# A change to a kernel

A Trainium2 kernel in raw Bass. Each change is traced through the code before it is run; then its result is given, and at the end why.

## The inputs

From the reference program:

~~~python
kernel_name = 'mk_prb_d2_jaxref_r8_a19ec6'
~~~

The reference program's inputs, by name, type and shape:

~~~text
L0_attn_qz: float32 [8, 512, 128]
L0_attn_ternary_factor_u: float32 [1024, 128]
L0_attn_ternary_factor_v: float32 [1024, 128]
L0_ffn_Wr: float32 [8, 128]
L0_ffn_Wqkv: float32 [8, 128, 384]
L0_ffn_Wo: float32 [8, 128, 128]
L1_attn_Wq: float32 [128, 64]
L1_attn_Wk: float32 [128, 64]
L1_attn_Wv: float32 [128, 64]
L1_attn_Wo: float32 [64, 128]
L1_attn_UL0: float32 [4, 4]
L1_attn_UL1: float32 [8, 8]
L1_attn_UL2: float32 [16, 8]
L1_attn_UL3: float32 [32, 8]
L1_attn_VR0: float32 [4, 4]
L1_attn_VR1: float32 [8, 8]
L1_attn_VR2: float32 [16, 8]
L1_attn_VR3: float32 [32, 8]
L1_attn_UR0: float32 [4, 4]
L1_attn_UR1: float32 [8, 8]
L1_attn_UR2: float32 [16, 8]
L1_attn_UR3: float32 [32, 8]
L1_attn_VL0: float32 [4, 4]
L1_attn_VL1: float32 [8, 8]
L1_attn_VL2: float32 [16, 8]
L1_attn_VL3: float32 [32, 8]
L1_ffn_w_gate: int32 [384, 128]
L1_ffn_w_up: int32 [384, 128]
L1_ffn_w_down: int32 [128, 384]
~~~

## The kernel

This version passes the check below. Parts that the changes do not touch are left out, as marked.

~~~python
from contextlib import ExitStack
import concourse.bass as bass
import numpy as np
from concourse import mybir
F32 = mybir.dt.float32
F32R = mybir.dt.float32r
I32 = mybir.dt.int32
ALU = mybir.AluOpType
ACT = mybir.ActivationFunctionType
AX = mybir.AxisListType
P = 128
B, T, D = 8, 512, 128
TB = T // P
EPS = 1e-5
C, R = 16, 64
PAIRS = C // 2
FACTOR_SCALE = 0.03125
E, KSEL = 8, 64
NROT = 64
EW = 3 * P + 2 * NROT + P
MASKED = -3.0e38
NPICK = 2 + 2 * E
DH, LEAF = 64, 4
LEVELS = [(4, 4, 8), (8, 8, 4), (16, 8, 2), (32, 8, 1)]
NF = 7
ROUNDS = 6
HIDDEN = 384
HC = HIDDEN // P
W_SCALE = 1.0 / 127.0
UNITS = 2 * TB
F_BANKS = 3
TH_SLOTS = 4
L1_STEPS = [("back", 0), ("norm", 0), ("k", 0), ("q", 0), ("v", 0)]
for _f in range(NF):
    L1_STEPS += [("B", _f), ("A", _f), ("C", _f)] + ([("D", _f)] if _f >= 2 else [])
for _h in range(HC):
    L1_STEPS += [("gate", _h), ("up", _h)]
L1_STEPS += [("den", 0), ("down", 0)]
NL = len(L1_STEPS)
STEP_AT = {s: n for n, s in enumerate(L1_STEPS)}
BY_ACT = ("norm", "v", "B")
N_ACT = sum(kind in BY_ACT for kind, _ in L1_STEPS)
N_DVE = NL - N_ACT
def emptied_before(step):
    own = step[0] in BY_ACT
    return sum((kind in BY_ACT) == own for kind, _ in L1_STEPS[:STEP_AT[step] + 1])
L1_STATS_SLOT, L1_ROWS_SLOT = 3, 5
L1_SLOTS = [2, 7, 8, 10, 13] + [n for n in range(15, 8 * 8) if n % 8 not in (3, 4)]
def round_of(kind, f):
    if f < 2:
        return 0, f
    return f - 1, 0 if kind == "C" else 1
def prep_index(g, k):
    return k - 1 if isinstance(g, int) and g < 0 else g * 5 + 3 + k
def build(nc, io):
    ctx = ExitStack()
    with ctx:
        def sb(name, shape, dt=F32):
            return ctx.enter_context(nc.sbuf_tensor(name, shape, dt))
        def sem(name):
            return ctx.enter_context(nc.semaphore(name))
        bank = [ctx.enter_context(nc.psum_tensor(f"bank{n}", [P, 512], F32)) for n in range(8)]
# ... lines 63 to 75 left out
        NA, NB_, ND = NF * P, NF * P, (NF - 2) * P
        e_str = sb("e_str", [P, NA + NB_ + ND], F32R)
        e_swp = sb("e_swp", [P, NA + NB_ + ND], F32R)
        E_AT = {"A": 0, "B": NA, "C": NA, "D": NA + NB_ - 2 * P}
        u_stk, v_stk, v_swp = (sb(n, [P, 2, 2, T], F32R) for n in ("u_stk", "v_stk", "v_swp"))
# ... lines 81 to 83 left out
        mr_s = sb("mr_s", [P, 2, 2, TB])
        mv1, ve1, rstd1 = sb("mv1", [P, B, TB, 2]), sb("ve1", [P, B, TB]), sb("rstd1", [P, B, TB])
        powc = sb("powc", [P, 1])
        sel_r = sb("sel_r", [P, TB, E * KSEL], F32R)
# ... lines 88 to 91 left out
        def view(a, shape):
            if len(shape) == 2:
                return a.rearrange("p (a b) -> p a b", a=shape[0])
            if len(shape) == 3:
                return a.rearrange("p (a b c) -> p a b c", a=shape[0], b=shape[1])
            return a
        ARENA, UPPER = 14848, 6924
        arena = sb("arena", [P, ARENA])
        early = ExitStack()
        def sb_early(name, shape):
            return early.enter_context(nc.sbuf_tensor(name, shape, F32))
# ... lines 103 to 107 left out
        def take(*shape):
            n = int(np.prod(shape))
            at[0] += n
            assert at[0] <= ARENA, at[0]
            return view(arena[:, at[0] - n:at[0]], shape)
        def take_upper(*shape):
            n = int(np.prod(shape))
            at_upper[0] += n
            assert at_upper[0] <= UPPER, at_upper[0]
            return view(upper[:, at_upper[0] - n:at_upper[0]], shape)
# ... lines 118 to 120 left out
        rvT = take(2, TB, E * B)
        rk_s = take(2, TB, E)
        iota1 = take(KSEL)
        tokens = take(T)
# ... lines 125 to 138 left out
        lg = take_upper(T)
        xn_g = take_upper(2, TB, D)
        stats1 = take_upper(B, TB, 6)
        table = take_upper(TB, P)
# ... lines 143 to 172 left out
        X_PARTS = 4
        X_PART = B // X_PARTS
# ... lines 175 to 179 left out
        s_stats, s_rstd = sem("stats_ready"), sem("rstd_ready")
        s_xn, s_xT, s_xnT = sem("xn_ready"), sem("xn_transposed"), sem("xn1T_ready")
        s_lg, s_lgc, s_lgd = sem("logits_done"), sem("logits_copied"), sem("logits_moved")
        s_ex, s_tk, s_tkT, s_rv = sem("router_exp"), sem("topk_done"), sem("topk_transposed"), sem("ranks_ready")
# ... lines 184 to 188 left out
        s_ymv = [sem("expert_y_moved0"), sem("expert_y_moved1")]
        s_xg, s_xgh = sem("gather_rows_ready"), sem("gather_rows_high_ready")
        s_qk_hi, s_xgs = sem("qk_passed_rows"), sem("picked_copied")
        s_selw, s_scat, s_ffn = (sem(n) for n in ("selT_ready", "scattered", "ffn_added"))
        s_chain = sem("dve_chain")
        s_prep_full, s_prep_free = sem("prep_bank_full"), sem("prep_bank_free")
        s_us, s_vs_rdy = sem("u_stack_ready"), sem("v_stack_ready")
        s_f, s_th, s_out, s_oe = sem("scores_full"), sem("tanh_done"), sem("unit_done"), sem("o_evacuated")
        s_oh, s_ol = sem("o_high_ready"), sem("o_low_ready")
        s_lf, s_la, s_ld = sem("l1_bank_full"), sem("l1_emptied_by_act"), sem("l1_emptied_by_dve")
        def wait_emptied(engine, step, L):
            if step[0] in BY_ACT:
                engine.wait_ge(s_la, L * N_ACT + emptied_before(step))
            else:
                engine.wait_ge(s_ld, L * N_DVE + emptied_before(step))
        s_stats2, s_rstd2, s_xn2 = sem("l1_stats"), sem("l1_rstd"), sem("l1_xn")
        s_min, s_exp, s_stk, s_tanh = sem("l1_min"), sem("l1_exp"), sem("l1_stack"), sem("l1_tanh")
        s_y, s_ysb, s_yo, s_yfree = sem("l1_y"), sem("l1_y_copied"), sem("l1_y_out"), sem("l1_y_bank_free")
        s_st = sem("stored")
        first_consts = [(ident, io["ident"]), (wr_w, io["wrT"])]
        consts = [(uT_w, io["uT"]), (vT_w, io["vT"]),
                  (u_w[:].rearrange("p (j d) -> p j d", j=PAIRS), io["u"].rearrange("(j p) d -> p j d", p=P)),
                  (v_w[:].rearrange("p (j d) -> p j d", j=PAIRS), io["v"].rearrange("(j p) d -> p j d", p=P)),
                  (kk_w, io["wk2"]), (qq_w, io["wq2"]), (vv_w, io["wv2"]), (wo2, io["wo2"]),
                  (top_w, io["top"]), (bot_w, io["bot"]), (zsel, io["zsel"])]
        phase_consts = [(table, io["table"].rearrange("(k p) c -> p k c", p=P)),
                        (causal, io["causal"]), (iota1, io["iota1"]),
                        (tokens, io["tokens"]), (token_at, io["token_at"])]
        wi_v = wi.rearrange("p (a b) -> p a b", a=3)
        def pairs(fori, body, tail=0):
            for n in range(2):
                body(n, n)
            fori(1, (B - tail) // 2, lambda m: [body(m * 2 + par, par) for par in range(2)])
            for n in range(B - tail, B):
                body(n, n % 2)
        def lagged(fori, first, second):
            def both(n, par):
                first(n + 1, 1 - par)
                second(n, par)
            first(0, 0)
            for n in range(2):
                both(n, n)
            fori(1, B // 2 - 1, lambda m: [both(m * 2 + par, par) for par in range(2)])
            both(B - 2, 0)
            second(B - 1, 1)
        def fori_of(engine):
            def fori(lo, hi, body):
                with engine.Fori(lo, hi) as m:
                    body(m)
            return fori
        def later(n):
            return not (isinstance(n, int) and n < 2)
        def after_first(n):
            return not (isinstance(n, int) and n < 1)
        block = ctx.enter_context(nc.Block())
        @block.sync
        def _(sp):
            for h in range(X_PARTS):
                part = slice(h * X_PART, (h + 1) * X_PART)
                sp.dma_start(x_all[:, part], io["x"][part].rearrange("b (k p) d -> p b k d", p=P)).then_inc(s_x[h], 16)
                if h == 0:
                    for dst, src in first_consts:
                        sp.dma_start(dst[:], src).then_inc(s_first, 16)
            for dst, src in consts + phase_consts:
                sp.dma_start(dst[:], src).then_inc(s_const, 16)
            for par in range(2):
                sp.dma_start(we[:, par], io["we"][par, :, 0:EW - P]).then_inc(s_we[par], 16)
                sp.dma_start(wo_e[:, par], io["we"][par, :, EW - P:EW]).then_inc(s_wo[par], 16)
            sp.wait_ge(s_lgc, B)
            sp.dma_start(lg[0:E * B].rearrange("q t -> q t"), lg8[0:E].rearrange("e b t -> e b t")).then_inc(s_lgd, 16)
            def load_qkv(n, par):
                sp.wait_ge(s_vd, n + 1)
                sp.dma_start(we[:, par], io["we"][n + 2, :, 0:EW - P]).then_inc(s_we[par], 16)
            def load_wo(n, par):
                sp.wait_ge(s_yd, n + 1)
                sp.dma_start(wo_e[:, par], io["we"][n + 2, :, EW - P:EW]).then_inc(s_wo[par], 16)
            sp.wait_ge(s_prep_w, 1)
            def move_rows(n, ep, par):
                sp.wait_ge(s_ys, n + 1)
                for half in range(2):
                    sp.dma_start(y_all[64 * par:64 * par + 64].rearrange("p (q r) e d -> p q r e d", r=2)[:, :, half, ep, :],
                                 y_s[64 * half:64 * half + 64, par]).then_inc(s_ymv[par], 16)
            load_qkv(0, 0)
            load_qkv(1, 1)
            with sp.Fori(0, E // 2 - 2) as m:
                for par in range(2):
                    n = m * 2 + par
                    load_wo(n, par)
                    move_rows(n, m, par)
                    load_qkv(n + 2, par)
            for par in range(2):
                load_wo(E - 4 + par, par)
                move_rows(E - 4 + par, E // 2 - 2, par)
            for par in range(2):
                move_rows(E - 2 + par, E // 2 - 1, par)
            with sp.Fori(0, B) as n:
                sp.wait_ge(s_ld, n * N_DVE + N_DVE)
                sp.dma_start(io["out"][n].rearrange("(k p) d -> p k d", p=P), x_all[:, n]).then_inc(s_st, 16)
            sp.wait_ge(s_st, 16 * B)
        @block.gpsimd
        def _(pool):
            pool.memset(powc[:], -0.5).then_inc(s_powc, 1)
            pool.memset(ones[:], 1.0).then_inc(s_ones, 1)
            pool.memset(xn1T[:, B, :], 0.0).then_inc(s_ones, 1)
            pool.dma_start(e_raw[:, 0:NA + NB_ + ND], io["e"]).then_inc(s_stage, 16)
            pool.dma_start(wi_v[:], io["wi"]).then_inc(s_stage, 16)
            pool.wait_ge(s_powc, 1)
            for h in range(X_PARTS):
                part = slice(h * X_PART, (h + 1) * X_PART)
                pool.wait_ge(s_stats, h + 1)
                pool.tensor_tensor(rstd1[:, part], ve1[:, part], powc[:].unsqueeze(2).broadcast_to([P, X_PART, TB]), ALU.pow)\
                    .then_inc(s_rstd, 1)
            pool.wait_ge(s_stage, 32)
            pool.tensor_copy(e_str[:], e_raw[:]).then_inc(s_hi, 1)
            pool.wait_ge(s_hi, 1)
            pool.tensor_scalar(wg[:], wi_v[:, 0], W_SCALE, None, ALU.mult)
            pool.tensor_scalar(wu[:], wi_v[:, 1], W_SCALE, None, ALU.mult)
            pool.tensor_scalar(wd[:], wi_v[:, 2].rearrange("p (h d) -> p h d", h=HC), W_SCALE, None, ALU.mult).then_inc(s_hi, 1)
            pool.wait_ge(s_hi, 2)
            pool.tensor_copy(e_swp[64:128, :], e_raw[64:128, :]).then_inc(s_hi, 1)
            pool.wait_ge(s_hi, 3)
            pool.tensor_tensor(e_swp[0:64, :], e_raw[0:64, :], e_str[0:64, :], ALU.subtract).then_inc(s_hi, 1)
            pool.wait_ge(s_hi, 4)
            for lo, n in ((2 * P, NA), (NA + 2 * P, NA + NB_), (NA + NB_, NA + NB_ + ND)):
                ins = pool.tensor_tensor(e_str[64:128, lo:n], e_raw[64:128, lo:n], e_str[64:128, lo:n], ALU.subtract)
            ins.then_inc(s_prep_w, 1)
            pool.wait_ge(s_ymv[0], 16 * E)
            pool.wait_ge(s_ymv[1], 16 * E)
            done = 4
            for whole in ([(uT_w, uv_hl[0]), (vT_w, uv_hl[1]), (wg, gu_hl[0]), (wu, gu_hl[1])], [(u_w, w_hl[0]), (v_w, w_hl[1])]):
                if whole[0][0] is u_w:
                    pool.wait_ge(s_prep_full, 2)
                for w, parts in whole:
                    pool.tensor_copy(parts[:, 0], w[:]).then_inc(s_hi, 1)
                done += len(whole)
                pool.wait_ge(s_hi, done)
                for w, parts in whole:
                    pool.tensor_tensor(parts[:, 1], w[:], parts[:, 0], ALU.subtract).then_inc(s_parts, 1)
                pool.wait_ge(s_parts, 4)
            with pool.Fori(0, B) as n:
                pool.wait_ge(s_stats2, n + 1)
                pool.tensor_tensor(rstd_s[:], ve[:], powc[:].broadcast_to([P, TB]), ALU.pow).then_inc(s_rstd2, 1)
        @block.vector
        def _(dve):
            chain = [0, 0]
            def link(ins):
                ins.then_inc(s_chain, 1)
                chain[1] += 1
                dve.wait_ge(s_chain, chain[0] + chain[1])
            def carry():
                nc.vector.memset(idle[:], 0.0)
            def loop(lo, hi, links, body):
                first = chain[0] + chain[1]
                with dve.Fori(lo, hi) as n:
                    chain[0], chain[1] = (n - lo if lo else n) * links + first, 0
                    body(n)
                    assert chain[1] == links, chain
                chain[0], chain[1] = first + (hi - lo) * links, 0
            def variances(n, mv):
                carry()
                for k in range(TB):
                    ins = nc.vector.bn_stats(stats[:, k], x_all[:, n, k])
                link(ins)
                carry()
                for k in range(TB):
                    ins = nc.vector.bn_aggr(mv[:, k], stats[:, k])
                return ins
            def normalised(dst, n, mean, inv):
                for k in range(TB):
                    ins = nc.vector.tensor_scalar(dst[:, k], x_all[:, n, k], mean[:, k], inv[:, k],
                                                  ALU.subtract, ALU.mult)
                return ins
            def first_norm(n, par):
                nc.vector.tensor_copy(mr_s[:, par, 0], mv1[:, n, :, 0])
                link(nc.vector.tensor_copy(mr_s[:, par, 1], rstd1[:, n]))
                return normalised(xn_g[:, par], n, mr_s[:, par, 0].unsqueeze(2), mr_s[:, par, 1].unsqueeze(2))
            def part_statistics(h):
                part = slice(h * X_PART, (h + 1) * X_PART)
                dve.wait_ge(s_x[h], 16)
                for n in range(h * X_PART, (h + 1) * X_PART):
                    for k in range(TB):
                        ins = nc.vector.bn_stats(stats1[:, n, k], x_all[:, n, k])
                link(ins)
                for n in range(h * X_PART, (h + 1) * X_PART):
                    for k in range(TB):
                        ins = nc.vector.bn_aggr(mv1[:, n, k], stats1[:, n, k])
                link(ins)
                nc.vector.tensor_scalar(ve1[:, part], mv1[:, part, :, 1], EPS, None, ALU.add).then_inc(s_stats, 1)
            def part_rows(h):
                dve.wait_ge(s_rstd, h + 1)
                for n in range(h * X_PART, (h + 1) * X_PART):
                    if n >= 2:
                        dve.wait_ge(s_xT, n - 1)
                    normalised(xn_g[:, n % 2], n, mv1[:, n, :, 0:1], rstd1[:, n].unsqueeze(2)).then_inc(s_xn, 1)
            part_statistics(0)
            for h in range(1, X_PARTS):
                part_statistics(h)
                part_rows(h - 1)
            part_rows(X_PARTS - 1)
            def dve_fori(links):
                return lambda lo, hi, body: loop(lo, hi, links, body)
            dve.wait_ge(s_const, 16 * (len(consts) + len(phase_consts)))
            link(nc.vector.tensor_copy(table_hl[:, 0], table[:].rearrange("p k c -> p (k c)")))
            for par in range(2):
                nc.vector.tensor_copy(values_hl[par][:, :, 0:2], token_at.unsqueeze(2).broadcast_to([P, TB, 2]))
            nc.vector.tensor_tensor(table_hl[:, 1], table[:].rearrange("p k c -> p (k c)"), table_hl[:, 0], ALU.subtract)
            dve.wait_ge(s_ex, 1)
            link(nc.vector.tensor_scalar_add(tk_val, tk_work, 1.0))
            link(nc.vector.reciprocal(tk_val, tk_val))
            for n in range(KSEL // 8):
                left = tk_work if n else tk_val
                link(nc.vector.max(tk_m8, left))
                link(nc.vector.match_replace(tk_work, tk_m8, left, -1.0))
            link(nc.vector.tensor_tensor(tk_mask, tk_work, tk_val, ALU.is_lt))
            link(nc.vector.tensor_tensor_scan(tk_pos, ones[0:E * B, :], tk_mask, 0.0, ALU.mult, ALU.add))
            nc.vector.tensor_tensor(tk_rank, tk_pos, tk_mask, ALU.mult).then_inc(s_tk, 1)
            rank_of, value_of = (rvT[:, a].rearrange("p k (e b) -> p k e b", e=E) for a in range(2))
            dve.wait_ge(s_rv, 1)
            def gather(n, par):
                if later(n):
                    dve.wait_ge(s_gath, n - 1)
                nc.vector.tensor_copy(values_hl[par][:, :, 2:2 + E], value_of[:, :, :, n])
                nc.vector.tensor_copy(rk_s[:, par], rank_of[:, :, :, n])
                first_norm(n, par).then_inc(s_xg, 1)
                xn = xn_g[:, par].rearrange("p k d -> p (k d)")
                nc.vector.tensor_tensor(values_hl[par][:, :, 2 + E:], value_of[:, :, :, n], values_hl[par][:, :, 2:2 + E], ALU.subtract)
                for k in range(TB):
                    ins = nc.vector.tensor_tensor(sels[par][:, k].rearrange("p (e q) -> p e q", e=E),
                                                  rk_s[:, par, k].unsqueeze(2).broadcast_to([P, E, KSEL]),
                                                  iota1.unsqueeze(1).broadcast_to([P, E, KSEL]), ALU.is_equal)
                dve.wait_ge(s_xgh, n + 1)
                nc.vector.tensor_tensor(xn_hl[:, par, 1], xn, xn_hl[:, par, 0], ALU.subtract).then_inc(s_sel, 1)
            pairs(dve_fori(2), gather)
            dve.wait_ge(s_gx, B)
            def expert_rows(n, par, m):
                dve.wait_ge(s_yd, n + 1)
                if after_first(m):
                    dve.wait_ge(s_ymv[par], m * 32)
                nc.vector.tensor_tensor(y_s[:, par], bank[7][:].rearrange("p (a m) -> p a m", a=TB),
                                        rinv.unsqueeze(2).broadcast_to([P, TB, P]), ALU.mult).then_inc(s_ys, 1)
            def expert(n, par, m):
                cg = csg[0:64, n].rearrange("p b q -> p (b q)")
                sg = csg[64:128, n].rearrange("p b q -> p (b q)")
                dve.wait_ge(s_q3, n * 3 + 1)
                if after_first(n):
                    dve.wait_ge(s_sc, n)
                nc.vector.tensor_tensor(t2q[0:64], bank[2][0:64], sg, ALU.mult)
                nc.vector.tensor_tensor(t2k[0:64], bank[2][64:128], sg, ALU.mult)
                dve.wait_ge(s_q3, n * 3 + 2)
                nc.vector.tensor_tensor(qf[0:64], bank[0][0:64], cg, ALU.mult)
                dve.wait_ge(s_q3, n * 3 + 3)
                link(nc.vector.tensor_tensor(kf[0:64], bank[1][0:64], cg, ALU.mult))
                nc.vector.tensor_tensor(qf[0:64], qf[0:64], t2q[0:64], ALU.add)
                nc.vector.tensor_tensor(kf[0:64], kf[0:64], t2k[0:64], ALU.add).then_inc(s_rope, 1)
                if after_first(n):
                    dve.wait_ge(s_pexp, n)
                    link(nc.vector.reciprocal(rinv[:], rsum[:]))
                    dve.wait_ge(s_pt, n)
                dve.wait_ge(s_sc, n + 1)
                link(nc.vector.scalar_tensor_tensor(s1[:], bank[4][:].rearrange("p (a m) -> p a m", a=TB), float(P) ** -0.5,
                                                    causal.unsqueeze(1).broadcast_to([P, TB, P]), ALU.mult, ALU.add))
                link(nc.vector.tensor_reduce(nmax[:], s1[:], AX.X, ALU.max))
                nc.vector.tensor_scalar(nmax[:], nmax[:], -1.0, None, ALU.mult).then_inc(s_sm, 1)
                if after_first(n):
                    expert_rows(n - 1, 1 - par, m if par else m - 1)
            expert(0, 0, 0)
            expert(1, 1, 0)
            expert(2, 0, 1)
            expert(3, 1, 1)
            loop(2, E // 2, 8, lambda m: [expert(m * 2 + par, par, m) for par in range(2)])
            dve.wait_ge(s_pexp, E)
            dve.wait_ge(s_ys, E - 1)
            link(nc.vector.reciprocal(rinv[:], rsum[:]))
            expert_rows(E - 1, 1, E // 2 - 1)
            def split(raw, stk, par):
                nc.vector.tensor_copy(stk[0:64, par, 0], raw[0:64])
                link(nc.vector.tensor_copy(stk[64:128, par, 1], raw[64:128]))
                nc.vector.tensor_tensor(stk[64:128, par, 0], raw[0:64], stk[0:64, par, 0], ALU.subtract)
                return nc.vector.tensor_tensor(stk[0:64, par, 1], raw[64:128], stk[64:128, par, 1], ALU.subtract)
            def prep_u(g, q, par):
                dve.wait_ge(s_prep_free, prep_index(g, 1) + 1)
                if q is not None:
                    dve.wait_ge(s_f, (q - 1) * 16)
                split(u_raw, u_stk, par).then_inc(s_us, 1)
            def prep_v(g, par):
                dve.wait_ge(s_prep_free, prep_index(g, 2) + 1)
                link(split(v_raw, v_stk, par))
                nc.vector.tensor_copy(v_swp[0:64, par], v_stk[64:128, par])
                nc.vector.tensor_copy(v_swp[64:128, par], v_stk[0:64, par]).then_inc(s_vs_rdy, 1)
            def add_g(i, j):
                dve.wait_ge(s_prep_full, prep_index(i * PAIRS + j, 0) + 1)
                if j == 1:
                    ins = nc.vector.tensor_scalar(gT[:], prep_bank[:], 0.5 * FACTOR_SCALE ** 2, None, ALU.mult)
                else:
                    ins = nc.vector.scalar_tensor_tensor(gT[:], prep_bank[:], 0.5 * FACTOR_SCALE ** 2, gT[:], ALU.mult, ALU.add)
                ins.then_inc(s_prep_free, 1)
            def evac_o(g, j, o, some_before):
                dve.wait_ge(s_out, g * 8 + 4 * (o + 1))
                if some_before:
                    dve.wait_ge(s_ol, g * 2 - 1 + o)
                nc.vector.tensor_scalar(o_s[:, o], o_bank[o][:], sums[:, o, j % 2:j % 2 + 1], None, ALU.add)\
                  .then_inc(s_oe, 1)
            def parts_of_o(g, o, some_before):
                dve.wait_ge(s_oe, g * 2 + o + 1)
                if some_before:
                    dve.wait_ge(s_prep_full, prep_index(g, 0) + 1)
                nc.vector.tensor_copy(o_hl[:, o, 0], o_s[:, o]).then_inc(s_oh, 1)
                dve.wait_ge(s_oh, g * 2 + o + 1)
                nc.vector.tensor_tensor(o_hl[:, o, 1], o_s[:, o], o_hl[:, o, 0], ALU.subtract).then_inc(s_ol, 1)
            def split2(src, stk):
                link(nc.vector.tensor_copy(stk[:], src[:]))
                nc.vector.tensor_tensor(stk[64:128], src[64:128], stk[64:128], ALU.subtract).then_inc(s_stk, 1)
            def l1_statistics(L):
                wait_emptied(dve, ("back", 0), L)
                link(variances(L, mv_s))
                nc.vector.tensor_scalar(ve[:], mv_s[:, :, 1], EPS, None, ALU.add).then_inc(s_stats2, 1)
            def l1_rows(L):
                dve.wait_ge(s_rstd2, L + 1)
                normalised(xn_s, L, mv_s[:, :, 0:1], rstd_s[:].unsqueeze(2)).then_inc(s_xn2, 1)
            def l1(step, L, banks):
                kind, f = step
                s, bk = L * NL + STEP_AT[step], banks[STEP_AT[step] % len(banks)]
                if kind == "back":
                    dve.wait_ge(s_lf, s + 1)
                    nc.vector.tensor_tensor(x_all[:, L], bk[:].rearrange("p (k d) -> p k d", k=TB), x_all[:, L],
                                            ALU.add).then_inc(s_ld, 1)
                elif kind in ("k", "q"):
                    nth = L * 2 + (1 if kind == "k" else 2)
                    if kind == "k":
                        wait_emptied(dve, ("norm", 0), L)
                        nc.vector.tensor_tensor(xn2_hl[:, 1], xn2T[:], xn2_hl[:, 0], ALU.subtract).then_inc(s_x2, 1)
                    dve.wait_ge(s_lf, s + 1)
                    nc.vector.tensor_scalar(kmin[:], bk[:], 0.0, None, ALU.min).then_inc(s_min, 1)
                    dve.wait_ge(s_exp, nth)
                    nc.vector.scalar_tensor_tensor(kf32[:], bk[:], 0.0, kexp[:], ALU.max, ALU.add).then_inc(s_ld, 1)
                    wait_emptied(dve, step, L)
                    split2(kf32, k_stk if kind == "k" else q_stk)
                elif kind == "v":
                    wait_emptied(dve, step, L)
                    split2(kf32, vl_stk)
                elif kind == "A":
                    dve.wait_ge(s_lf, s + 1)
                    wait_emptied(dve, ("B", f), L)
                    nc.vector.tensor_tensor(ab[:], bk[:], (bs6 if f == NF - 1 else bs)[:], ALU.mult).then_inc(s_ld, 1)
                    wait_emptied(dve, step, L)
                    link(nc.vector.tensor_tensor_scan(pre[:], ones[:], ab[:], 0.0, ALU.mult, ALU.add))
                elif kind in "CD":
                    r, half = round_of(kind, f)
                    dve.wait_ge(s_lf, s + 1)
                    if kind == "C" and r >= 2:
                        dve.wait_ge(s_y, L * ROUNDS + r - 1)
                    nc.vector.tensor_tensor(pc[half][:, r % 2], bk[:], pre[:], ALU.mult).then_inc(s_ld, 1)
                elif kind == "den":
                    dve.wait_ge(s_lf, s + 1)
                    nc.vector.tensor_scalar(small[:, 0:TB], bk[:, 0:TB], 1e-6, None, ALU.max).then_inc(s_ld, 1)
                    wait_emptied(dve, step, L)
                    link(nc.vector.reciprocal(small[:, TB:2 * TB], small[:, 0:TB]))
                    dve.wait_ge(s_yo, L + 1)
                    for k in range(TB):
                        ins = nc.vector.scalar_tensor_tensor(x_all[:, L, k], y_bank[:, k * P:(k + 1) * P], small[:, TB + k:TB + k + 1],
                                                             x_all[:, L, k], ALU.mult, ALU.add)
                    ins.then_inc(s_yfree, 1)
                elif kind == "gate":
                    if f:
                        wait_emptied(dve, ("up", f - 1), L)
                    dve.wait_ge(s_tanh, L * HC + f + 1)
                    nc.vector.scalar_tensor_tensor(gated[:], tg[:], 1.0, bk[:], ALU.add, ALU.mult).then_inc(s_ld, 1)
                elif kind == "up":
                    dve.wait_ge(s_lf, s + 1)
                    wait_emptied(dve, ("gate", f), L)
                    nc.vector.scalar_tensor_tensor(hid[:, f], gated[:], 0.5, bk[:], ALU.mult, ALU.mult).then_inc(s_ld, 1)
                elif kind == "down":
                    dve.wait_ge(s_lf, s + 1)
                    dve.wait_ge(s_yfree, L + 1)
                    nc.vector.tensor_tensor(x_all[:, L], bk[:].rearrange("p (k d) -> p k d", k=TB), x_all[:, L],
                                            ALU.add).then_inc(s_ld, 1)
            def split_rows(batch):
                link(nc.vector.tensor_copy(xn1_hl[:, 0], xn1T[:, batch]))
                nc.vector.tensor_tensor(xn1_hl[:, 1], xn1T[:, batch], xn1_hl[:, 0], ALU.subtract).then_inc(s_x1, 1)
            prep_u(-1, None, 0)
            prep_v(-1, 0)
            split_rows(0)
            dve.wait_ge(s_ymv[0], 32 * (E // 2))
            dve.wait_ge(s_ymv[1], 32 * (E // 2))
            def weights_back(n, par):
                mine = picks[:, n].rearrange("p (c s) -> p c s", s=NPICK)
                if later(n):
                    dve.wait_ge(s_scat, n - 1)
                nc.vector.tensor_copy(iv_s[:, par, 0], mine[:, :, 0])
                for h in range(2):
                    rows = slice(64 * h, 64 * h + 64)
                    high, low = (picks[rows, n, base:base + (E // 2 - 1) * (NPICK + 2) + 1:NPICK + 2] for base in (2 + h, 2 + E + h))
                    ins = nc.vector.tensor_tensor(iv_s[rows, par, 1], high, low, ALU.add)
                link(ins)
                for e2 in range(E // 2):
                    ins = nc.vector.tensor_scalar(selT[:, par, e2], tokens[:], iv_s[:, par, 0, e2:e2 + 1], iv_s[:, par, 1, e2:e2 + 1],
                                                  ALU.is_equal, ALU.mult)
                ins.then_inc(s_selw, 1)
            def add_experts(n, par):
                dve.wait_ge(s_scat, n + 1)
                nc.vector.tensor_tensor(x_all[:, n], bank[par][:].rearrange("p (k d) -> p k d", k=TB), x_all[:, n],
                                        ALU.add).then_inc(s_ffn, 1)
            lagged(dve_fori(2), weights_back, add_experts)
            dve.wait_ge(s_ffn, B)
            nc.vector.memset(bs6[64:128], 1.0)
            dve.wait_ge(s_parts, 6)
            def iteration(i, attn, second):
                steps = iter(L1_STEPS if second else [])
                if not attn:
                    add_g(i, 0)
                    l1(next(steps), i - 1, last_banks)
                    l1_statistics(i - 1)
                    l1_rows(i - 1)
                    for st in steps:
                        l1(st, i - 1, last_banks)
                    return
                for j in range(PAIRS):
                    g = i * 8 + j
                    for u in range(UNITS):
                        if u == TB:
                            parts_of_o(g, 0, second or j)
                        if u == 1 and (second or j):
                            add_g(i, j)
                        if second and j * UNITS + u == L1_STATS_SLOT:
                            l1_statistics(i - 1)
                        if second and j * UNITS + u == L1_ROWS_SLOT:
                            l1_rows(i - 1)
                        if second and j * UNITS + u in L1_SLOTS[:NL]:
                            l1(next(steps), i - 1, [l1_bank])
                        if u == 2:
                            prep_u(g, g + 1 if second or j else None, (j + 1) % 2)
                        if u == 3:
                            prep_v(g, (j + 1) % 2)
# ... lines 622 to 629 left out
            def body(i):
                iteration(i, True, True)
            loop(1, B, 3 * PAIRS + 1 + 2 + 3 + NF + 1, body)
            iteration(B, False, True)
        @block.scalar
        def _(act):
            def copy(dst, src):
                return nc.scalar.activation(dst, src, ACT.Copy)
            def transposed(n, par):
                act.wait_ge(s_xT, n + 1)
                copy(xn1T[:, n], bank[par][:]).then_inc(s_xnT, 1)
            def logits(n, par):
                act.wait_ge(s_lg, n + 1)
                copy(lg8[0:E, n], bank[2 + par][0:E]).then_inc(s_lgc, 1)
# ... lines 644 to 648 left out
            def picked(n, par):
                act.wait_ge(s_gath, n + 1)
                copy(xgT[:, :, n, :], bank[par][:].rearrange("p (e q) -> p e q", e=E))
                copy(csg[:, :, n, :], bank[2 + par][:].rearrange("p (e q) -> p e q", e=E))
                copy(picks[:, n], bank[4 + par][:, 0:(E // 2) * NPICK]).then_inc(s_gx, 1)
            def high_part(n, par):
                act.wait_ge(s_xg, n + 1)
                copy(xn_hl[:, par, 0], xn_g[:, par].rearrange("p k d -> p (k d)")).then_inc(s_xgh, 1)
            lagged(fori_of(act), high_part, picked)
            def picked_rows(n):
                copy(xg_s[:], xgT[:, n].rearrange("p b q -> p (b q)")).then_inc(s_xgs, 1)
            def attended(n, first):
                act.wait_ge(s_pt, n + 1)
                if not first:
                    act.wait_ge(s_av, n)
                copy(ptT[:].rearrange("p a m -> p (a m)"), bank[5][:]).then_inc(s_ptc, 1)
                act.wait_ge(s_av, n + 1)
                if not first:
                    act.wait_ge(s_yd, n)
                copy(avT[:].rearrange("p a m -> p (a m)"), bank[6][:]).then_inc(s_avc, 1)
            def expert(n, par):
# ... lines 670 to 675 left out
                if after_first(n):
                    attended(n - 1, not later(n))
                act.wait_ge(s_vd, n + 1)
                copy(v_s[:].rearrange("p a m -> p (a m)"), bank[3][:]).then_inc(s_vs, 1)
# ... lines 680 to 686 left out
            picked_rows(0)
            pairs(fori_of(act), expert, 2)
            attended(E - 1, False)
            def prep_raw(g, k, raw, total, par, q):
                act.wait_ge(s_prep_full, prep_index(g, k) + 1)
                if not (isinstance(g, int) and g < 0):
                    act.wait_ge(s_us if k == 1 else s_vs_rdy, g + 1)
                    act.wait_ge(s_prep_full, 4 if isinstance(g, int) and g == 0 else prep_index(g, 0))
                if q is not None:
                    act.wait_ge(s_oe, (q - 1) * 2)
                nc.scalar.activation(raw[:], prep_bank[:], ACT.Copy, accum_out=total[:, par:par + 1]).then_inc(s_prep_free, 1)
            def prep_tok(g, k, tok, par, q):
                act.wait_ge(s_prep_full, prep_index(g, k) + 1)
                if q is not None:
                    act.wait_ge(s_out, (q - 1) * 8)
                copy(tok[:, par].rearrange("p k c -> p (k c)"), prep_bank[:]).then_inc(s_prep_free, 1)
            def tanh_unit(i, n0):
                for n in (n0, n0 + 1):
                    act.wait_ge(s_f, i * 128 + n + 1)
                    if n0 >= 4:
                        act.wait_ge(s_out, i * 64 + n0 // 2 - 1)
                    elif not isinstance(i, int):
                        act.wait_ge(s_out, i * 64 + n0 // 2 - 1)
                    nc.scalar.activation(th[:, n % TH_SLOTS], f_bank[n % F_BANKS][:], ACT.Tanh,
                                         scale=0.5 * FACTOR_SCALE ** 2).then_inc(s_th, 1)
            def l1(step, L, banks):
# ... lines 713 to 718 left out
                elif kind in ("k", "q"):
                    nth = L * 2 + (1 if kind == "k" else 2)
                    act.wait_ge(s_min, nth)
                    nc.scalar.activation(kexp[:], kmin[:], ACT.Exp).then_inc(s_exp, 1)
# ... lines 723 to 726 left out
                elif kind == "B":
# ... lines 728 to 730 left out
                    if f == NF - 1:
                        copy(bs6[0:64], bk[0:64]).then_inc(s_la, 1)
                    else:
                        copy(bs[:], bk[:]).then_inc(s_la, 1)
                elif kind == "up" and f == 0:
# ... lines 736 to 747 left out
            def iteration(i, attn, second):
                steps = iter(L1_STEPS if second else [])
                if attn:
                    tanh_unit(i, 0)
                    for j in range(PAIRS):
                        g = i * 8 + j
                        q = g + 1
                        for u in range(UNITS):
                            if j * UNITS + u < PAIRS * UNITS - 1:
                                tanh_unit(i, 2 * (j * UNITS + u + 1))
                            q1 = q if second or j else None
                            if u == 2:
                                prep_raw(g, 1, u_raw, sums[:, 1], (j + 1) % 2, q1)
# ... lines 761 to 766 left out
                            if second and j * UNITS + u in L1_SLOTS[:NL]:
                                l1(next(steps), i - 1, [l1_bank])
                else:
                    for st in steps:
                        l1(st, i - 1, last_banks)
# ... lines 772 to 776 left out
        def _(pe):
            def mm(out, lhsT, rhs, start=True, stop=True):
                return nc.tensor.matmul(out, lhsT, rhs, start=start, stop=stop)
            pe.wait_ge(s_first, 16 * len(first_consts))
            def transposes(n, par):
                pe.wait_ge(s_xn, n + 1)
                if later(n):
                    pe.wait_ge(s_xnT, n - 1)
                for k in range(TB):
                    ins = nc.tensor.transpose(bank[par][:, k * P:(k + 1) * P], xn_g[:, par, k], ident[:])
                ins.then_inc(s_xT, 1)
            def logits(n, par):
                pe.wait_ge(s_xnT, n + 1)
                if later(n):
                    pe.wait_ge(s_lgc, n - 1)
                mm(bank[2 + par][0:E], wr_w[:], xn1T[:, n]).then_inc(s_lg, 1)
# ... lines 793 to 800 left out
            pe.wait_ge(s_rv, 1)
            def gather(n, par):
                pe.wait_ge(s_sel, n + 1)
                if later(n):
                    pe.wait_ge(s_gx, n - 1)
                for out, parts in ((bank[par], xn_hl[:, par]), (bank[2 + par], table_hl)):
                    for k in range(TB):
                        for h in range(2):
                            mm(out[:], parts[:, h, k * P:(k + 1) * P], sels[par][:, k], k == h == 0, k == TB - 1 and h == 1)
                for e2 in range(E // 2):
                    for k in range(TB):
                        ins = mm(bank[4 + par][:, e2 * NPICK:(e2 + 1) * NPICK], sels[par][:, k, e2 * P:(e2 + 1) * P],
                                 values_hl[par][:, k], k == 0, k == TB - 1)
                ins.then_inc(s_gath, 1)
            pairs(fori_of(pe), gather)
            pe.wait_ge(s_gx, B)
            pe.wait_ge(s_const, 16 * (len(consts) + len(phase_consts)))
            def probabilities_back(n, par, m, first):
                pe.wait_ge(s_pexp, n + 1)
                if not first:
                    pe.wait_ge(s_ptc, n)
                for a in range(TB):
                    ins = nc.tensor.transpose(bank[5][:, a * P:(a + 1) * P], s1[:, a], ident[:])
                ins.then_inc(s_pt, 1)
            def attend(n, par, m, first):
                pe.wait_ge(s_ptc, n + 1)
                pe.wait_ge(s_vs, n + 1)
                if not first:
                    pe.wait_ge(s_avc, n)
                for a in range(TB):
                    ins = mm(bank[6][:, a * P:(a + 1) * P], v_s[:, a], ptT[:, a])
                ins.then_inc(s_av, 1)
            def expert_out(n, par, m, first):
                pe.wait_ge(s_avc, n + 1)
                pe.wait_ge(s_wo[par], m * 16 + 16)
                if not first:
                    pe.wait_ge(s_ys, n)
                for a in range(TB):
                    ins = mm(bank[7][:, a * P:(a + 1) * P], avT[:, a], wo_e[:, par])
                ins.then_inc(s_yd, 1)
            def expert(n, par, m):
                w = we[:, par]
                xg = xgT[:, n].rearrange("p b q -> p (b q)")
                before = (n - 1, 1 - par, m if par else m - 1, not later(n))
                pe.wait_ge(s_we[par], m * 16 + 16)
                if after_first(n):
# ... lines 847 to 877 left out
            def product(bk, w_hl, cols, x_hl):
                mm(bk[:], w_hl[:, 0, cols], x_hl[:, 0], True, False)
                mm(bk[:], w_hl[:, 0, cols], x_hl[:, 1], False, False)
                return mm(bk[:], w_hl[:, 1, cols], x_hl[:, 0], False, True)
            def prep(g, k, j, batch):
# ... lines 883 to 885 left out
                if k in (1, 2) and isinstance(g, int) and g < 0:
                    ins = mm(prep_bank[:], (uT_w if k == 1 else vT_w)[:, pair], xn1T[:, 0])
                elif k in (1, 2):
                    if j == 0 and k == 1:
                        pe.wait_ge(s_x1, batch + 1)
                    ins = product(prep_bank, uv_hl[k - 1], pair, xn1_hl)
                else:
                    if k == 3:
                        pe.wait_ge(s_prep_free, prep_index(g, 2) + 1)
                    for t in range(TB):
                        ins = nc.tensor.transpose(prep_bank[:, t * P:(t + 1) * P], (u_raw if k == 3 else v_raw)[:, t * P:(t + 1) * P],
                                                  ident[:])
                ins.then_inc(s_prep_full, 1)
            def project(g, j):
                pe.wait_ge(s_prep_free, prep_index(g, 0))
                pe.wait_ge(s_ol, g * 2)
                was = (j - 1) % PAIRS
                passes = [(o, a, b) for o in range(2) for a, b in ((0, 0), (0, 1), (1, 0))]
                for n, (o, a, b) in enumerate(passes):
                    ins = mm(prep_bank[:], w_hl[o][:, a, was * D:(was + 1) * D], o_hl[:, o, b], n == 0, n == len(passes) - 1)
                ins.then_inc(s_prep_full, 1)
            def scores(i, un):
# ... lines 908 to 912 left out
                for h in range(2):
# ... lines 914 to 920 left out
                    if o == 0:
                        mm(bk[:], v_stk[:, par, h, cols], u_stk[:, par, h], True, False)
                        ins = mm(bk[:], v_swp[:, par, h, cols], u_stk[:, par, h], False, True)
                    else:
                        mm(bk[:], u_stk[:, par, h, cols], v_stk[:, par, h], True, False)
                        ins = mm(bk[:], u_stk[:, par, h, cols], v_swp[:, par, h], False, True)
                    ins.then_inc(s_f, 1)
            def weighted(i, un, first_batch):
# ... lines 929 to 931 left out
                if u == 0:
                    pe.wait_ge(s_prep_free, 4 if first_batch and j == 0 else prep_index(g - 1, 4) + 1)
                if blk == 0 and not (first_batch and j == 0):
                    pe.wait_ge(s_oe, g * 2 - 1 + o)
# ... lines 936 to 941 left out
            def spread(bk, step, f):
                at0 = E_AT[step] + f * P
                src = {"A": k_stk, "B": vl_stk, "C": q_stk, "D": q_stk}[step]
                ins = mm(bk[:], e_str[:, at0:at0 + P], src[:], True, f < 2)
                if f >= 2:
                    ins = mm(bk[:], e_swp[:, at0:at0 + P], src[:], False, True)
                return ins
            def y_round(r, L):
                wait_emptied(pe, ("C", 1) if r == 0 else ("D", r + 1), L)
                mm(y_bank[0:64], top_w[:, r], pc[0][:, r % 2], r == 0, r == ROUNDS - 1)
                mm(y_bank[64:128], bot_w[:, r], pc[1][:, r % 2], r == 0, r == ROUNDS - 1).then_inc(s_y, 1)
# ... lines 953 to 1001 left out
            def scatter(n, par):
                pe.wait_ge(s_selw, n + 1)
                if later(n):
                    pe.wait_ge(s_ffn, n - 1)
                for k in range(TB):
                    for e2 in range(E // 2):
                        ins = mm(bank[par][:, k * P:(k + 1) * P], selT[:, par, e2, k * P:(k + 1) * P], y_all[:, n, e2],
                                 e2 == 0, e2 == E // 2 - 1)
                ins.then_inc(s_scat, 1)
            pairs(fori_of(pe), scatter)
            pe.wait_ge(s_ffn, B)
            pe.wait_ge(s_prep_w, 1)
            pe.wait_ge(s_ones, 2)
            def iteration(i, attn, second):
                steps = iter(L1_STEPS if second else [])
                if not attn:
                    project(i * PAIRS, 0)
# ... lines 1019 to 1023 left out
                for j in range(PAIRS):
                    g = i * PAIRS + j
                    for u in range(UNITS):
# ... lines 1027 to 1032 left out
                        if u in (2, 3, 5, 6):
                            prep(g, {2: 1, 3: 2, 5: 3, 6: 4}[u], (j + 1) % PAIRS, i if j < PAIRS - 1 else i + 1)
                        if second and un in L1_SLOTS[:NL]:
                            l1(next(steps), i - 1, [l1_bank])
# ... lines 1037 to 1042 left out
def tables():
# ... lines 1044 to 1050 left out
    return {
# ... lines 1052 to 1054 left out
        "tokens": np.tile(np.arange(T, dtype=np.float32), (P, 1)),
        "token_at": (np.arange(TB)[None, :] * P + at[:, None]).astype(np.float32),
        "iota1": np.tile(np.arange(1, KSEL + 1, dtype=np.float32), (P, 1)),
        "zsel": (at >= 64).astype(np.float32)[:, None],
    }
def laid_out(x):
# ... lines 1061 to 1075 left out
    for lv, (bs, r, nodes) in enumerate(LEVELS):
        UL, VR, UR, VL = (x[f"L1_attn_{w}{lv}"] for w in ("UL", "VR", "UR", "VL"))
# ... lines 1078 to 1087 left out
    e = np.concatenate([ea, eb, ed[:, 2 * P:]], axis=1)
    tiles = lambda a: a.reshape(NF, P, DH)
    top_w = np.stack([tiles(top)[t] for t in (0, 2, 3, 4, 5, 6)], axis=1)
    bot_w = np.stack([tiles(top)[1]] + [tiles(bot)[t] for t in (2, 3, 4, 5, 6)], axis=1)
    twice = lambda w: np.concatenate([w, w], axis=1)
    wd = x["L1_ffn_w_down"].T.reshape(HC, P, D).transpose(1, 0, 2).reshape(P, HIDDEN)
    return {
# ... lines 1095 to 1103 left out
def kernel(**inputs):
    import concourse.bacc as bacc
    from concourse.bass_utils import run_bass_kernel_spmd
    nc = bacc.Bacc("TRN2", target_bir_lowering=False, num_devices=1)
    arrays, io = {}, {}
    for name, a in {**laid_out({k: np.asarray(v) for k, v in inputs.items()}), **tables()}.items():
        a = np.ascontiguousarray(a)
        arrays[f"in_{name}"] = a
        io[name] = nc.dram_tensor(f"in_{name}", a.shape, mybir.dt.from_np(a.dtype), kind="ExternalInput").ap()
    io["out"] = nc.dram_tensor("out_0", (B, T, D), F32, kind="ExternalOutput").ap()
    build(nc, io)
    return run_bass_kernel_spmd(nc, [arrays], core_ids=[0]).results[0]["out_0"]
~~~

## The check

Each version is built for the chip and then run in the instruction-level simulator with its race detector on. The run must end, and the outputs must be finite and agree with the reference within bounds. A version can fail by a data race, a semaphore race, a deadlock, NaN or inf, wrong values, a read of memory that it has not written, or a refusal by the build. The simulator fills memory that was never written with NaN and refuses most reads of bytes that still belong to an earlier tile.

## Change 1, to the kernel above

~~~diff
--- before.py
+++ after.py
@@ -392,6 +392,9 @@
             for par in range(2):
                 nc.vector.tensor_copy(values_hl[par][:, :, 0:2], token_at.unsqueeze(2).broadcast_to([P, TB, 2]))
             nc.vector.tensor_tensor(table_hl[:, 1], table[:].rearrange("p k c -> p (k c)"), table_hl[:, 0], ALU.subtract)
+            for n in range(2):
+                dve.wait_ge(s_xT, B - 1 + n)
+                normalised(xn_g[:, n], n, mv1[:, n, :, 0:1], rstd1[:, n].unsqueeze(2)).then_inc(s_xg, 1)
             dve.wait_ge(s_ex, 1)
             link(nc.vector.tensor_scalar_add(tk_val, tk_work, 1.0))
             link(nc.vector.reciprocal(tk_val, tk_val))
@@ -409,7 +412,8 @@
                     dve.wait_ge(s_gath, n - 1)
                 nc.vector.tensor_copy(values_hl[par][:, :, 2:2 + E], value_of[:, :, :, n])
                 nc.vector.tensor_copy(rk_s[:, par], rank_of[:, :, :, n])
-                first_norm(n, par).then_inc(s_xg, 1)
+                if later(n):
+                    first_norm(n, par).then_inc(s_xg, 1)
                 xn = xn_g[:, par].rearrange("p k d -> p (k d)")
                 nc.vector.tensor_tensor(values_hl[par][:, :, 2 + E:], value_of[:, :, :, n], values_hl[par][:, :, 2:2 + E], ALU.subtract)
                 for k in range(TB):
@@ -418,7 +422,9 @@
                                                   iota1.unsqueeze(1).broadcast_to([P, E, KSEL]), ALU.is_equal)
                 dve.wait_ge(s_xgh, n + 1)
                 nc.vector.tensor_tensor(xn_hl[:, par, 1], xn, xn_hl[:, par, 0], ALU.subtract).then_inc(s_sel, 1)
-            pairs(dve_fori(2), gather)
+            gather(0, 0)
+            gather(1, 1)
+            loop(1, B // 2, 2, lambda m: [gather(m * 2 + par, par) for par in range(2)])
             dve.wait_ge(s_gx, B)
             def expert_rows(n, par, m):
                 dve.wait_ge(s_yd, n + 1)
~~~

### Trace

1. The diff, hunk by hunk.
 - Hunk 1: after the `table_hl` subtract, two waits on `s_xT` (7, then 8), two writes of `xn_g[:, 0]` and `xn_g[:, 1]` (batches 0 and 1) from `mv1` and `rstd1`, and two increments of `s_xg`.
 - Hunk 2: in `gather`, `first_norm` (`mr_s`, one `link` on `s_chain`, `xn_g`, `s_xg`) runs only for `later(n)`.
 - Hunk 3: `pairs(dve_fori(2), gather)` becomes two direct calls and `loop(1, B // 2, 2, ...)`.

2. Are the early `xn_g` writes clear of PE's reads? Slot 0 last held batch 6 and slot 1 batch 7. PE's `transposes(n, par)` ends with `ins.then_inc(s_xT, 1)`, so batch 6 is read once `s_xT` is 7, and batch 7 once it is 8. The waits `B - 1 + n` give exactly 7 and 8.

3. Can those waits hang? Transpose 7 needs `s_xn` at 8, which `part_rows(3)` has already issued on DVE, and `s_xnT` at 6 from ACT's `transposed`. Neither printed line needs a later DVE instruction, so the waits are met.

4. Are the operands ready and legal? `mv1` was linked in `part_statistics`, and `rstd1` was covered for batches 0 and 1 by `dve.wait_ge(s_rstd, h + 1)` at h = 0. The form is the one `part_rows` issues: SBUF tensor, `[P, 1]` scalars of one dtype. Nothing new is allocated.

5. Do the `s_xg` counts still match? Early writes give 1 and 2; batches 2 to 7 give 3 to 8. ACT's `high_part` waits for `n + 1`, so each batch has its count. Only DVE increments it.

6. Can ACT now overwrite `xn_hl` too early? `high_part(0)` stands after ACT's router lines, which are partly left out, so their exact order cannot be read. Within the printed lines `xn_hl[:, 0, 0]` has no earlier reader, and its DVE reader waits for `s_xgh`. Batch 2 rewrites `xn_g[:, 0]` after gather 0 waited for `s_xgh` at 1, so ACT's read is over.

7. Does the chain count hold? Gathers 0 and 1 now link zero times. The loop runs m = 1, 2, 3 with two gathers each, one link per gather: `chain[1]` is 2 and equals `links`. `first` is taken from the current count, so the base falls by 2 consistently. The assert holds.

8. What else did the removed `first_norm` supply to gathers 0 and 1? Its `link(nc.vector.tensor_copy(mr_s[:, par, 1], ...))` made DVE wait for `s_chain` after the two copies ahead of it. Those are the copy into `values_hl[par][:, :, 2:2 + E]` and `nc.vector.tensor_copy(rk_s[:, par], ...)`. After it come the subtract reading `values_hl[par][:, :, 2:2 + E]` and the `is_equal` ops reading `rk_s[:, par, k]`.

9. Gather 0 by hand, new code: `later(0)` is false, so there is no `s_gath` wait and no link. The stream is copy to `values_hl[0]`, copy to `rk_s[:, 0]`, subtract reading `values_hl[0]`, four `is_equal` reading `rk_s[:, 0]`, then `dve.wait_ge(s_xgh, 1)`. Does a wait stand between writer and reader? The only one, on `s_xgh`, comes after all the reads, and neither copy increments a semaphore. Gather 1 has the same stream with slot 1. Gather 2 keeps its link.

10. Is queue order enough? The Trainium skill's VectorE page says the drain between ops does not make a same-engine read-after-write safe, and that a semaphore is one cure. It also reports that one intervening DVE op removed the staleness measured. One op does stand in between here: the `rk_s` copy before the subtract, and the subtract before the first `is_equal`. That is a measured remedy for timing, not an ordering a race detector can see through a semaphore. The kernel itself waits for a same-engine write-then-read: `parts_of_o` waits for `s_oe`, raised by DVE's own `evac_o`; whether it does so though other work lies between rests on left-out lines.

11. Other removed cover: `mr_s` is first written in gather 2 and linked there. `xn_hl[:, par, 1]` reads `xn_g` after `s_xgh`, which follows ACT's read of the finished rows. Both close.

12. Weighing: semaphore counts, slot reuse and the chain assert hold. The fault is two unordered write-then-read pairs on DVE, over `values_hl[par]` and `rk_s[:, par]`, in gathers 0 and 1, present on every schedule. Values might still come out right, so the race detector is expected to report first: a data race.

Verdict before the run: it fails with a data race (chance of passing: 8 in 100).

### Result

The version failed with a data race.

~~~text
RaceCondition: Single-core race (core 0)
READ(v_swp) without proper synchronization with prior op WRITE(v_swp) which is DVE instruction #134, but this READ is only synchronized with DVE instructions through #133.
Prior Instruction I-447 : DVE TensorCopy wait:S[ranks_ready]>=1 out=[dt.float32r@v_swp_set+1026:[[2048, 128], [18, 4], [1, 8]]] in=[dt.float32@arena_set+12544:[[14848, 128], [8, 32]]] 
Current Instruction I-449 : DVE TensorTensor out=[dt.float32r@v_swp_set+1034:[[2048, 128], [18, 4], [1, 8]]] in=[dt.float32@arena_set+12544:[[14848, 128], [8, 32]], dt.float32r@v_swp_set+1026:[[2048, 128], [18, 4], [1, 8]]] op=AluOpType.subtract 
~~~

## Trying a fix

Step 9 found this: I-449, gather 0's subtract, reads v_swp_set+1026, which copy I-447 (DVE #134) wrote; cover reaches only #133. A repair must supply a wait or an explicit drain in place of the lost wait. Linking the `rk_s` copy when `later(n)` is false covers both pairs and keeps the early rows.

~~~diff
--- before.py
+++ after.py
@@ -412,7 +412,9 @@
                     dve.wait_ge(s_gath, n - 1)
                 nc.vector.tensor_copy(values_hl[par][:, :, 2:2 + E], value_of[:, :, :, n])
-                nc.vector.tensor_copy(rk_s[:, par], rank_of[:, :, :, n])
+                ranks = nc.vector.tensor_copy(rk_s[:, par], rank_of[:, :, :, n])
                 if later(n):
                     first_norm(n, par).then_inc(s_xg, 1)
+                else:
+                    link(ranks)
                 xn = xn_g[:, par].rearrange("p k d -> p (k d)")
                 nc.vector.tensor_tensor(values_hl[par][:, :, 2 + E:], value_of[:, :, :, n], values_hl[par][:, :, 2:2 + E], ALU.subtract)
~~~

The link puts a wait on `s_chain` after both copies and before their readers in gathers 0 and 1. It adds one count per direct call before `loop` takes `first`; the looped gathers still link twice per iteration, so the assert holds. No space or new semaphore is needed. The remaining risk is ACT's earlier `high_part` against left-out router lines or an aliased buffer, which is likely ordered by ACT's own stream. Chance of passing: 90 in 100.

The patched version passed the check.

The run confirms that a wait on `s_chain` after the two copies clears the reported race, and that the earlier `xn_g` writes then pass the check; the patched version was not run on a chip. The patch cures the fault and gives up only freedom from that wait in gathers 0 and 1. The forecast's ACT order rests on left-out router lines, as its "likely" says. No other place to mend shows.

## Why change 1 failed

The deciding rule is the one behind the message: a DVE read of what an earlier DVE op wrote needs a wait or an explicit drain between them. The Trainium skill's VectorE page agrees that the drain between ops does not make it safe. Before the change, the `link` inside `first_norm` supplied that wait. The page also says one intervening DVE op removed the staleness it measured; one stands between here, so harm on a chip is unclear and not run.

The trace in hindsight. The verdict was right, and steps 8 and 9 decided it. The message confirms the `values_hl` pair. The `rk_s` pair of step 9 was not reported; the patched version waits for it too.

Recounted, steps 2, 3, 5 and 7 hold: `s_xT` at 7 and 8, `s_xg` at 1 to 8, m = 1, 2, 3, and in the failing version a chain base lower by 2. The patched version brings that base back to its old count.

Step 10's "though other work lies between" rests on left-out lines, since no call of `evac_o` is printed. Step 6 says that its ACT order cannot be read. The result bears out step 10: one intervening op does not satisfy the checker.

To carry over. When a change makes a helper conditional or removes it, list each wait inside it and check which earlier accesses, those of the same engine included, it also ordered before later ones, including accesses to buffers the helper never touches.
